# A change to a kernel

A Trainium2 kernel in raw Bass. Each change is traced through the code before it is run; then its result is given, and at the end why.

## The inputs

From the reference program:

~~~python
kernel_name = 'mk_decoder_preln_d1_seqx_r4_b736e5'
~~~

The reference program's inputs, by name, type and shape:

~~~text
x: float32 [16, 128, 256]
ctx_1024: float32 [16, 128, 256]
L0_attn_WQ: float32 [16, 16, 256]
L0_attn_WK: float32 [16, 16, 256]
L0_attn_WV: float32 [16, 16, 256]
L0_attn_WO: float32 [16, 256, 16]
L0_xattn_W_q: float32 [256, 256]
L0_xattn_b_q: float32 [256]
L0_xattn_W_k: float32 [256, 256]
L0_xattn_b_k: float32 [256]
L0_xattn_W_v: float32 [256, 256]
L0_xattn_b_v: float32 [256]
L0_xattn_W_o: float32 [256, 256]
L0_xattn_b_o: float32 [256]
L0_ffn_wqkv: float32 [2, 256, 1536]
L0_ffn_q_scale: float32 [2, 64]
L0_ffn_k_scale: float32 [2, 64]
L0_ffn_wo: float32 [2, 512, 256]
L0_ffn_ln_g: float32 [2, 256]
L0_ffn_ln_b: float32 [2, 256]
L0_ffn_w1: float32 [2, 256, 1364]
L0_ffn_b1: float32 [2, 1364]
L0_ffn_w2: float32 [2, 682, 256]
L0_ffn_b2: float32 [2, 256]
~~~

## The kernel

This version passes the check below. Parts that the changes do not touch are left out, as marked.

~~~python
from contextlib import ExitStack
from types import SimpleNamespace
import numpy as np
import concourse.bass as bass
from concourse import mybir
F32 = mybir.dt.float32
I32 = mybir.dt.int32
ALU = mybir.AluOpType
ACT = mybir.ActivationFunctionType
AX = mybir.AxisListType
P = 128
NS = 16
D = 256
KT = D // P
EPS = 1e-5
NORM_FLOOR = 1e-24
# ... lines 17 to 20 left out
HEADS = 8
DH = 64
INNER = HEADS * DH
HID = int(D * 4 * 2 / 3)
# ... lines 25 to 30 stand in the diff
    if isinstance(count, int) and count <= 0:
        return
    eng.wait_ge(sem, count)
def fewest(a, b):
# ... lines 35 to 48 stand in the diff
    dve.tensor_scalar(y.bitcast(I32), t.bitcast(I32), -1.0, RSQRT_MAGIC, ALU.mult, ALU.add).then_inc(sem, 1)
    for i in range(NEWTON):
        dve.wait_ge(sem, base + 2 + 3 * i)
        dve.scalar_tensor_tensor(t, y, -0.5, y, ALU.mult, ALU.mult).then_inc(sem, 1)
        dve.wait_ge(sem, base + 3 + 3 * i)
        dve.tensor_tensor(t, t, x, ALU.mult).then_inc(sem, 1)
        dve.wait_ge(sem, base + 4 + 3 * i)
        dve.scalar_tensor_tensor(y, t, 1.5, y, ALU.add, ALU.mult).then_inc(sem, 1)
def decoder_kernel(nc, a, out):
    with ExitStack() as ctx:
        def sb(name, shape, dt=F32):
            return ctx.enter_context(nc.sbuf_tensor(name, shape, dt))
        def sem(name):
            return ctx.enter_context(nc.semaphore(name))
        X = sb("X", [P, NS, D])
        Y = sb("Y", [P, NS, D])
        YS = sb("YS", [P, NS, P])
        bn = sb("bn", [P, 2, 6])
        mv = sb("mv", [P, NS, 2])
        vare = sb("vare", [P, NS])
        rstd = sb("rstd", [P, NS])
        nt = sb("nt", [P, NS])
# ... lines 71 to 92 left out
        qkb = [sb(f"qkb{i}", [P, 2, INNER]) for i in range(2)]
        qT = [sb(f"qT{i}", [P, 4, P]) for i in range(2)]
        kB = [sb(f"kB{i}", [P, 2, 8 * P]) for i in range(2)]
        own = sb("own", [P, 8])
        V = sb("V", [P, NS, INNER])
# ... lines 98 to 101 left out
        rsum = [sb(f"rsum{i}", [P, 16]) for i in range(2)]
        row = [sb(f"row{i}", [P, D]) for i in range(2)]
        mv1 = sb("mv1", [P, 2])
# ... lines 105 to 117 stand in the diff
        gate = [ob[:, i * GS * P:(i + 1) * GS * P] for i in range(2)]
        hid = rot_ab[:].rearrange("p a b -> p (a b)")[:, 0:FT * GS * P].rearrange("p (f n) -> p f n", f=FT)
        banks = [ctx.enter_context(nc.psum_tensor(f"bank{i}", [P, BANK], F32)) for i in range(8)]
# ... lines 121 to 128 left out
        def load(eng, s, dst, src):
            eng.dma_start(dst, src).then_inc(s, 16)
            n_loads[s.name] = n_loads.get(s.name, 0) + 16
        def load_mlp(eng, s, l):
            full = HID // P * P
            load(eng, s, w_1[:], a["w_1"][l])
            load(eng, s, w_2[:, 0:HID // P, :], a["w_2"][l, 0:full, :].rearrange("(f p) d -> p f d", p=P))
            load(eng, s, w_2[0:HID - full, HID // P, :], a["w_2"][l, full:HID, :])
        x_t = a["x"].rearrange("s t d -> t s d")
        with nc.Block() as block:
            @block.sync
            def _(sp):
                for i in range(4):
                    sp.dma_start(X[:, 4 * i:4 * i + 4, :], x_t[:, 4 * i:4 * i + 4, :]).then_inc(ld_x[i], 16)
# ... lines 143 to 147 left out
                load(sp, ld_const, own[:], a["c_own"])
# ... lines 149 to 152 left out
                for i, b in enumerate(("b_q", "b_k", "b_v", "b_o")):
                    load(sp, ld_cross, b_cross[:, i, :], a[b].broadcast_to([P, D]))
# ... lines 155 to 159 left out
                for l in range(DEPTH):
                    load(sp, ld_small, qks[:, l, 0, :], a["q_scale"][l:l + 1, :].broadcast_to([P, DH]))
                    load(sp, ld_small, qks[:, l, 1, :], a["k_scale"][l:l + 1, :].broadcast_to([P, DH]))
                    load(sp, ld_small, b_2[:, l, :], a["b2"][l:l + 1, :].broadcast_to([P, D]))
# ... lines 164 to 167 left out
            def _(dve):
                done = 0
                for half, (lo, hi) in enumerate(((0, 4), (4, NS))):
                    for s in range(lo, hi):
# ... lines 172 to 174 left out
                        dve.bn_stats(bn[:, 0, :], X[:, s, :]).then_inc(stat, 1)
# ... lines 176 to 179 left out
                    dve.tensor_scalar(vare[:, lo:hi], mv[:, lo:hi, 1], EPS, None, ALU.add).then_inc(stat, 1)
                    done += 1
                    dve.wait_ge(stat, done)
# ... lines 183 to 188 stand in the diff
            ln_b=ln_b, ln_g=ln_g, load_mlp=load_mlp, mask=mask, masked=masked, mv=mv, mv1=mv1,
            n_loads=n_loads, negmax=negmax, nt=nt, oT=oT, ob=ob, own=own, pT=pT, probs=probs, qT=qT,
            qkb=qkb, qks=qks, ra=ra, raw=raw, rb=rb, rec=rec, rn=rn, rot=rot, rots=rots, row=row,
            rstd=rstd, rsum=rsum, rt=rt, shift=shift, sq=sq, ss=ss, vare=vare, w_1=w_1, w_2=w_2,
# ... lines 193 to 202 left out
def attention(nc, m, kind, layer):
    a = m.a
    cross, local = kind == "cross", kind == "local"
    causal = not cross
    tag = f"{kind}{layer}_"
    heads, dh = (HEADS, DH) if local else (16, 16)
# ... lines 209 to 214 stand in the diff
    S = (S0, S1)
    WB = PJ1 if local else PJ0
    signals = {n: nc.alloc_semaphore(name=tag + n) for n in (
        "xn_ready", "xT_bank", "xT_ready", "projA", "projB", "evacA", "evacB", "qT_bank", "kT_bank",
        "qT_ready", "kT_ready", "quad_scores", "quad_negmax", "quad_probs", "quad_pT_bank", "quad_pT",
        "quad_out", "rec_ready", "o_ready", "oT_bank", "oT_ready", "wo_bank", "added", "stats",
# ... lines 221 to 227 stand in the diff
    KR = 2
    XR = 2 if local else 1
    ROT = 3
    qk_done = G.qk_ready if cross or local else G.evacA
    def key_blocks(par):
        return m.kB[par][:].rearrange("p a b -> p (a b)").rearrange("p (t c) -> p t c", t=OT_TILES)
    with nc.Block() as block:
        if cross:
# ... lines 236 to 241 stand in the diff
        if local and layer:
            @block.sync
            def _(sp):
# ... lines 245 to 248 left out
        def _(pe):
            w_in = m.w_qkv if local else m.w_cross if cross else m.w_self
            w_out = m.wo_loc if local else m.wo_cross if cross else m.wo_self
            def transpose_inputs(n, par):
                if not is_sample(n):
                    return
                pe.wait_ge(G.xn_ready, n + 1)
# ... lines 256 to 262 stand in the diff
                last.then_inc(G.xT_bank, 1)
            def project(bank, par, lo, n_cols, signal, tiles=0):
                for k in range(KT):
                    last = pe.matmul(bank[:, 0:n_cols], m.xT[par][:, tiles + k, :],
                                     w_in[:, k, lo:lo + n_cols], start=k == 0, stop=k == KT - 1)
                last.then_inc(signal, 1)
            def project_a(n, par):
                if not is_sample(n):
                    return
                pe.wait_ge(G.xT_ready, XR * (n + 1))
                if local:
                    wait(pe, G.evacC, n)
                else:
                    wait(pe, G.evacA, n)
                    wait(pe, G.added, n - 3)
                project(PJ0, par, 0, D if cross else 2 * D, G.projA)
            def project_b(n, par):
                if not is_sample(n):
                    return
                if not local:
# ... lines 283 to 289 stand in the diff
                    project(PJ1, par, D, 2 * D, G.projB, KT)
                else:
                    project(PJ1, par, 2 * D, D, G.projB)
            def project_c(n, par):
                if not local or not is_sample(n):
                    return
                pe.wait_ge(G.evacA, n + 1)
                project(PJ0, par, 2 * INNER, INNER, G.projC)
            def transpose_qk(n, par):
# ... lines 299 to 314 stand in the diff
                wait(pe, G.quad_masked if causal else G.quad_probs, s * NQ + q - 1)
                t, n_heads = (2 * q, 2) if local else (q // 2, QUAD)
                for i in range(QUAD // n_heads):
                    at = 0 if local else q % 2 * QUAD * P
                    last = pe.matmul(S[q % 2][:, i * n_heads * P:(i + 1) * n_heads * P], m.qT[par][:, t + i, :],
# ... lines 320 to 331 stand in the diff
                pe.wait_ge(G.quad_pT, s * NQ + q + 1)
                for j in range(QUAD):
                    h = QUAD * q + j
                    last = pe.matmul(OB[:, h * dh:(h + 1) * dh], m.pT[q % 2][:, j, :],
                                     m.V[:, s, h * dh:(h + 1) * dh], start=True, stop=True)
                last.then_inc(G.quad_out, 1)
            def transpose_out(n):
# ... lines 339 to 347 stand in the diff
                last.then_inc(G.oT_bank, 1)
            def project_out(n):
# ... lines 350 to 356 stand in the diff
                                     start=i == 0, stop=i == OT_TILES - 1)
                last.then_inc(G.wo_bank, 1)
            def shift_tokens(n, par):
# ... lines 360 to 367 stand in the diff
                pe.wait_ge(G.weights, 32)
# ... lines 369 to 421 stand in the diff
                if not is_sample(n):
                    return
                wait(dve, G.xT_bank, n - 1)
                if local and layer:
                    copy(m.xn[par][:], m.Y[:, n, :]).then_inc(G.xn_ready, 1)
                    return
                if local:
                    dve.tensor_scalar(m.Y[:, n, :], m.X[:, n, :], m.mv[:, n, 0:1], m.rstd[:, bass.ds(n, 1)],
                                      ALU.subtract, ALU.mult).then_inc(G.y_ready, 1)
                dve.tensor_scalar(m.xn[par][:], m.X[:, n, :], m.mv[:, n, 0:1], m.rstd[:, bass.ds(n, 1)],
                                  ALU.subtract, ALU.mult).then_inc(G.xn_ready, 1)
            def copy(out, in_):
                return dve.tensor_scalar(out, in_, 1.0, None, ALU.mult)
            def heads_of(ap):
                return ap.rearrange("p (h c) -> p h c", h=heads)
            def read_a(n, par):
                if local or not is_sample(n):
                    return
                dve.wait_ge(G.projA, n + 1)
                wait(dve, G.kT_bank, n - 1)
                if cross:
                    dve.tensor_tensor(m.qkb[par][:, 0, 0:D], PJ0[:, 0:D], m.b_cross[:, 0, :], ALU.add).then_inc(G.evacA, 1)
                else:
                    dve.tensor_copy(m.qkb[par][:, :, 0:D], PJ0[:].rearrange("p (w c) -> p w c", w=2)).then_inc(G.evacA, 1)
            def read_b(n, par):
                if not is_sample(n):
                    return
                if local:
                    rotate(n)
                    return
                dve.wait_ge(G.projB, n + 1)
                if cross:
                    dve.tensor_tensor(m.qkb[par][:, 1, 0:D], PJ1[:, 0:D], m.b_cross[:, 1, :], ALU.add).then_inc(G.qk_ready, 1)
                    dve.tensor_tensor(m.V[:, n, 0:D], PJ1[:, D:2 * D], m.b_cross[:, 2, :], ALU.add).then_inc(G.evacB, 1)
                else:
                    copy(m.V[:, n, 0:D], PJ1[:, 0:D]).then_inc(G.evacB, 1)
# ... lines 458 to 464 stand in the diff
                    return ap.rearrange("p w (h c) -> p w h c", h=heads)
                dve.tensor_tensor(split(m.ra), split(m.raw[:]), factor(0, 0, dh), ALU.mult).then_inc(G.rotated, 1)
# ... lines 467 to 484 stand in the diff
                src = S[q % 2][:].rearrange("p (h c) -> p h c", h=QUAD)
                if causal:
                    dve.tensor_tensor(m.masked[q % 2][:], src, m.mask[:].unsqueeze(1).broadcast_to([P, QUAD, P]),
                                      ALU.add).then_inc(G.quad_masked, 1)
                    dve.wait_ge(G.quad_masked, i + 1)
                    src = m.masked[q % 2][:]
                dve.tensor_reduce(m.negmax[q % 2][:], src, AX.X, ALU.max, negate=True).then_inc(G.quad_negmax, 1)
            def normalise(n, par):
                if not is_sample(n):
                    return
                dve.wait_ge(G.quad_out, (n + 1) * NQ)
                wait(dve, G.o_ready, n)
                dve.reciprocal(m.rec[:, 0:heads], m.rsum[par][:, 0:heads]).then_inc(G.rec_ready, 1)
                dve.wait_ge(G.rec_ready, n + 1)
                wait(dve, G.oT_bank, n)
                dve.tensor_tensor(m.ob[:, 0:width].rearrange("p (h c) -> p h c", h=heads),
                                  heads_of(OB[:, 0:width]),
                                  m.rec[:, 0:heads].unsqueeze(2).broadcast_to([P, heads, dh]),
                                  ALU.mult).then_inc(G.o_ready, 1)
            def statistics(n, pieces, kept, source):
# ... lines 505 to 508 left out
                copy(kept, source).then_inc(G.kept, 1)
                dve.bn_aggr(m.mv1[:], m.bn[:, 0:len(pieces), :].rearrange("p a b -> p (a b)")).then_inc(G.aggregated, 1)
                dve.wait_ge(G.aggregated, n + 1)
                copy(m.mv[:, n, :], m.mv1[:]).then_inc(G.mv_kept, 1)
            def add_back(n, par):
                if not is_sample(n):
                    return
                dve.wait_ge(G.wo_bank, n + 1)
                R = m.Y if local else m.X
# ... lines 518 to 522 left out
                dve.tensor_tensor(row[:], WB[:, 0:D], R[:, n, :], ALU.add).then_inc(G.added, 1)
                dve.wait_ge(G.added, n + 1)
                if local:
                    copy(R[:, n, :], row[:]).then_inc(G.y_kept, 1)
                    return
                if cross:
                    dve.tensor_tensor(row[:], row[:], m.b_cross[:, 3, :], ALU.add).then_inc(G.biased, 1)
                    dve.wait_ge(G.biased, n + 1)
                statistics(n, (row[:],), R[:, n, :], row[:])
            def shifted_stats(n, par):
                if not local or not is_sample(n):
                    return
                dve.wait_ge(G.shifted, n + 1)
                statistics(n, (m.row[par][:, 0:P], TR1[:, 0:P]), m.YS[:, n, :], TR1[:, 0:P])
            if cross or (local and not layer):
                dve.tensor_scalar(m.vare[:], m.mv[:, :, 1], EPS, None, ALU.add).then_inc(G.start, 1)
                dve.wait_ge(G.start, 1)
                rsqrt(dve, m.rstd[:], m.vare[:], m.nt[:], G.start, 1)
                dve.wait_ge(G.start, 1 + RSQRT_OPS)
            if cross:
                dve.wait_ge(m.ld_cross, m.n_loads[m.ld_cross.name])
            if local:
                if not layer:
                    dve.wait_ge(m.ld_small, m.n_loads[m.ld_small.name])
                for w in range(2):
                    sc = m.qks[:, layer, w, :]
                    dve.tensor_tensor(m.rots[:, w, 0, :], m.rot[:, w, 0, :], sc, ALU.mult).then_inc(G.scaled, 1)
                    for t in range(2):
                        lo, hi = t * dh // 2, (t + 1) * dh // 2
                        other = sc[:, (1 - t) * dh // 2:(2 - t) * dh // 2]
                        dve.tensor_tensor(m.rots[:, w, 1, lo:hi], m.rot[:, w, 1, lo:hi], other,
                                          ALU.mult).then_inc(G.scaled, 1)
                dve.wait_ge(G.scaled, 6)
# ... lines 556 to 621 stand in the diff
                if not is_sample(n):
                    return
                act.wait_ge(G.xT_bank, n + 1)
                wait(act, G.projC if local else G.projB, n - 1)
                src = TR0[:, 0:nT * P].rearrange("p (t c) -> p t c", t=nT)
                if not local:
                    act.copy(m.xT[par][:, 0:nT, :], src).then_inc(G.xT_ready, 1)
                    return
                act.copy(m.xT[par][:, 1, 1:P], src[:, 1, 0:P - 1]).then_inc(G.xT_ready, 1)
                act.copy(m.xT[par][:, 0, :], src[:, 0, :]).then_inc(G.xT_ready, 1)
            def read_qT(n, par):
                if not is_sample(n):
                    return
                act.wait_ge(G.qT_bank, n + 1)
                wait(act, G.quad_scores, (n - 1) * NQ)
                act.activation(m.qT[par][:, 0:OT_TILES, :],
                               TR0[:, 0:width].rearrange("p (t c) -> p t c", t=OT_TILES), ACT.Copy,
                               scale=1.0 if local else 0.25).then_inc(G.qT_ready, 1)
            def square(n, which):
                if not is_sample(n):
                    return
                act.wait_ge(G.projB if which else G.projA, n + 1)
                wait(act, G.rotated, ROT * n)
                wait(act, G.sumsq, n)
                done = G.evacB if which else G.evacA
                act.copy(m.raw[:, which, :], (PJ1 if which else PJ0)[:]).then_inc(done, 1)
# ... lines 648 to 658 stand in the diff
                if q == 0:
                    wait(act, G.rec_ready, s - 1)
# ... lines 661 to 667 left out
            def read_oT(n):
                if not is_sample(n):
                    return
                act.wait_ge(G.oT_bank, n + 1)
                wait(act, G.wo_bank, n)
                act.copy(m.oT[:, 0:OT_TILES, :],
                         TR1[:, 0:width].rearrange("p (t c) -> p t c", t=OT_TILES)).then_inc(G.oT_ready, 1)
            if local:
# ... lines 676 to 727 stand in the diff
def mlp(nc, m, layer, out):
    GS = m.GS
    NG = NS // GS
# ... lines 731 to 733 left out
    signals = {n: nc.alloc_semaphore(name=tag + n) for n in (
        "start", "hn_ready", "hT_bank", "hT_ready", "tile_in", "gate_ready", "hid_ready", "out_bank",
        "biased", "added", "stored")}
    G = SimpleNamespace(**signals)
    NORMS = 2 * GS
    A, GB, W2B, TB = m.banks[0:2], m.banks[2:4], m.banks[4:6], m.banks[6]
    def over_groups(eng, body):
        body(0)
        with eng.Fori(1, NG - 1, 1) as i:
            body(i)
        body(NG - 1)
    def is_group(i):
        return not isinstance(i, int) or i < NG
    with nc.Block() as block:
        @block.tensor
        def _(pe):
# ... lines 750 to 761 left out
            def body(i):
                pe.wait_ge(G.hT_ready, KT * (i + 1))
                for f, (lo, nf) in enumerate(TILES):
                    wait(pe, G.hid_ready, i * FT + f - 1)
                    for bank, at in ((GB[f % 2], HID + lo), (A[f % 2], lo)):
# ... lines 767 to 771 left out
                wait(pe, G.added, GS * i)
                for f, (lo, nf) in enumerate(TILES):
# ... lines 774 to 778 left out
            over_groups(pe, body)
        @block.scalar
        def _(act):
            def body(i):
                for f, (lo, nf) in enumerate(TILES):
                    act.wait_ge(G.tile_in, i * FT + f + 1)
                    wait(act, G.hid_ready, i * FT + f - 1)
                    act.activation(m.gate[f % 2][0:nf, :], GB[f % 2][0:nf, 0:N], ACT.Gelu,
                                   bias=m.b_1[0:nf, layer, 1, f:f + 1]).then_inc(G.gate_ready, 1)
            over_groups(act, body)
        @block.vector
        def _(dve):
            def normed(i):
                if not is_group(i):
                    return
                wait(dve, G.hT_bank, i)
                for gs in range(GS):
                    for k, src in enumerate((m.Y, m.YS)):
                        s = i * GS + gs
                        dve.tensor_scalar(m.hn[:, gs, k * P:(k + 1) * P], src[:, s, 0:P], m.mv[:, s, 0:1],
                                          m.rstd[:, bass.ds(s, 1)], ALU.subtract, ALU.mult).then_inc(G.hn_ready, 1)
            def read_hT(i):
# ... lines 801 to 804 left out
                for k in range(KT):
                    dve.tensor_scalar(m.hT[:, k, :].rearrange("p (g c) -> p g c", g=GS),
                                      TB[:].rearrange("p (g k c) -> p k g c", g=GS, k=KT)[:, k],
                                      m.ln_g[:, layer, k:k + 1], m.ln_b[:, layer, k:k + 1],
                                      ALU.mult, ALU.add).then_inc(G.hT_ready, 1)
            dve.tensor_scalar(m.vare[:], m.mv[:, :, 1], EPS, None, ALU.add).then_inc(G.start, 1)
            dve.wait_ge(G.start, 1)
            rsqrt(dve, m.rstd[:], m.vare[:], m.nt[:], G.start, 1)
            dve.wait_ge(G.start, 1 + RSQRT_OPS)
            normed(0)
            read_hT(0)
            normed(1)
            def body(i):
                for f, (lo, nf) in enumerate(TILES):
                    dve.wait_ge(G.gate_ready, i * FT + f + 1)
                    wait(dve, G.out_bank, i)
                    dve.scalar_tensor_tensor(m.hid[0:nf, f, :], A[f % 2][0:nf, 0:N], m.b_1[0:nf, layer, 0, f:f + 1],
                                             m.gate[f % 2][0:nf, :], ALU.add, ALU.mult).then_inc(G.hid_ready, 1)
                read_hT(i + 1)
                normed(i + 2)
                dve.wait_ge(G.out_bank, i + 1)
                dve.wait_ge(G.biased, (1 + final) * (i + 1))
                for gs in range(GS):
                    s = i * GS + gs
                    dve.tensor_tensor(m.Y[:, s, :], W2B[gs][:, 0:D], m.Y[:, s, :], ALU.add).then_inc(G.added, 1)
            body(0)
            with dve.Fori(1, NG - 2, 1) as i:
                body(i)
            body(NG - 2)
            body(NG - 1)
        @block.gpsimd
        def _(pool):
            def body(i):
                pool.wait_ge(G.hn_ready, NORMS * (i + 1))
                y = m.Y[:, bass.ds(i * GS, GS), :]
                pool.tensor_tensor(y, y, m.b_2[:, layer, :].unsqueeze(1).broadcast_to([P, GS, D]),
                                   ALU.add).then_inc(G.biased, 1)
                if final:
                    pool.wait_ge(G.biased, 2 * i + 1)
                    pool.tensor_tensor(y, y, m.X[:, bass.ds(i * GS, GS), :], ALU.add).then_inc(G.biased, 1)
            over_groups(pool, body)
        if final:
            @block.sync
            def _(sp):
                def body(i):
                    sp.wait_ge(G.added, GS * (i + 1))
                    sp.dma_start(out.rearrange("s t d -> t s d")[:, bass.ds(i * GS, GS), :],
                                 m.Y[:, bass.ds(i * GS, GS), :]).then_inc(G.stored, 16)
# ... lines 853 to 906 left out
~~~

## The check

Each version is built for the chip and then run in the instruction-level simulator with its race detector on. The run must end, and the outputs must be finite and agree with the reference within bounds. A version can fail by a data race, a semaphore race, a deadlock, NaN or inf, wrong values, a read of memory that it has not written, or a refusal by the build. The simulator fills memory that was never written with NaN and refuses most reads of bytes that still belong to an earlier tile.

## Change 1, to the kernel above

~~~diff
--- before.py
+++ after.py
@@ -25,6 +25,7 @@
 FT = -(-HID // P)
 TILES = [(i * P, min(P, HID - i * P)) for i in range(FT)]
 RSQRT_MAGIC = float(0x5F3759DF)
+RSQRT_MAGIC_OF_HALF = float(0x5F3759DF - 0x400000)
 NEWTON = 3
 RSQRT_OPS = 2 + 3 * NEWTON
 def wait(eng, sem, count):
@@ -35,14 +36,16 @@
     return min(a, b) if isinstance(a, int) else a
 def is_sample(n):
     return not isinstance(n, int) or 0 <= n < NS
+AHEAD, BEHIND = 2, 3
+LOOP_FROM = 4
 def over_samples(eng, body):
-    body(0, 0)
-    body(1, 1)
-    with eng.Fori(1, NS // 2 - 1) as pair:
+    for s in range(-AHEAD, LOOP_FROM):
+        body(s, s % 2)
+    with eng.Fori(LOOP_FROM // 2, NS // 2 - 1) as pair:
         body(pair * 2, 0)
         body(pair * 2 + 1, 1)
-    body(NS - 2, 0)
-    body(NS - 1, 1)
+    for s in range(NS - 2, NS + BEHIND):
+        body(s, s % 2)
 def rsqrt(dve, y, x, t, sem, base):
     dve.tensor_scalar(t.bitcast(I32), x.bitcast(I32), 1, None, ALU.logical_shift_right).then_inc(sem, 1)
     dve.wait_ge(sem, base + 1)
@@ -105,13 +108,14 @@
         rec = sb("rec", [P, 16])
         ob = sb("ob", [P, INNER])
         oT = sb("oT", [P, INNER // P, P])
+        three_halves = sb("three_halves", [P, 16])
         raw = sb("raw", [P, 2, INNER])
         sq = sb("sq", [P, 2, INNER])
         rot_ab = sb("rot_ab", [P, 4, INNER])
         ra, rb = rot_ab[:, 0:2, :], rot_ab[:, 2:4, :]
-        ss = sb("ss", [P, 16])
-        rn = sb("rn", [P, 16])
-        rt = sb("rt", [P, 16])
+        ss = [sb(f"ss{i}", [P, 16]) for i in range(2)]
+        rn = [sb(f"rn{i}", [P, 16]) for i in range(2)]
+        rt = [sb(f"rt{i}", [P, 16]) for i in range(2)]
         GS = 2
         hn = sq[:, 0, :].rearrange("p (g d) -> p g d", g=GS)
         hT = sq[:, 1, :].rearrange("p (k n) -> p k n", k=KT)
@@ -183,6 +187,7 @@
                     rsqrt(dve, rstd[:, lo:hi], vare[:, lo:hi], nt[:, lo:hi], rs0, half * RSQRT_OPS)
                 dve.wait_ge(rs0, 2 * RSQRT_OPS)
         m = SimpleNamespace(
+            three_halves=three_halves,
             GS=GS, V=V, X=X, Y=Y, YS=YS, a=a, b_1=b_1, b_2=b_2, b_cross=b_cross, banks=banks, bn=bn,
             cx=cx, gate=gate, hT=hT, hid=hid, hn=hn, ident=ident, kB=kB, ld_const=ld_const,
             ld_cross=ld_cross, ld_loc=ld_loc, ld_mlp=ld_mlp, ld_self=ld_self, ld_small=ld_small,
@@ -209,6 +214,8 @@
     per_tile = P // dh
     width = heads * dh
     NQ = heads // QUAD
+    LAG = 2
+    OUT = 2 if local else 1
     OT_TILES = width // P
     nT = 2 * KT if cross else KT
     PJ0, PJ1, TR0, TR1, S0, S1, PTB, OB = m.banks
@@ -221,7 +228,7 @@
         "aggregated", "mv_kept", "kept", "start",
         *(["quad_masked"] if causal else []),
         *(["qk_ready", "ctx0", "ctx1", "biased"] if cross else []),
-        *(["qk_ready", "projC", "evacC", "squared", "rotated", "sumsq", "clipped", "rsq", "rotsum",
+        *(["qk_ready", "projC", "evacC", "squared", "rotated", "sumsq", "clipped", "halved", "seeded", "newton", "rotsum",
            "shifted", "y_kept", "scaled", "y_ready", "half_shifted", "zeroed", "weights"] if local else []))}
     G = SimpleNamespace(**signals)
     ctx_in = (G.ctx0, G.ctx1) if cross else None
@@ -236,6 +243,8 @@
             @block.sync
             def _(sp):
                 def body(s, par):
+                    if not is_sample(s):
+                        return
                     wait(sp, G.xT_bank, s - 1)
                     sp.dma_start(m.cx[par][:], a["ctx"][s]).then_inc(ctx_in[par], 16)
                 over_samples(sp, body)
@@ -256,7 +265,7 @@
                 if cross:
                     pe.wait_ge(ctx_in[par], (n - par) * 8 + 16)
                 wait(pe, G.xT_ready, XR * n)
-                wait(pe, G.qT_ready, n - 1)
+                wait(pe, G.qT_ready, n)
                 for i in range(nT):
                     src = m.xn[par] if i < KT else m.cx[par]
                     last = pe.transpose(TR0[:, i * P:(i + 1) * P], src[:, i % KT * P:(i % KT + 1) * P], m.ident[:])
@@ -283,7 +292,7 @@
                     wait(pe, G.evacB, n)
                 else:
                     wait(pe, G.evacB, n)
-                    wait(pe, G.added, n - 3)
+                    wait(pe, G.added, n - 4)
                     project(PJ1, par, INNER, INNER, G.projB)
                     return
                 if cross:
@@ -299,16 +308,20 @@
                 if not is_sample(n):
                     return
                 pe.wait_ge(qk_done, n + 1)
-                wait(pe, G.xT_ready, XR * fewest(n + 2, NS))
+                wait(pe, G.xT_ready, XR * (n + 1))
                 for i in range(OT_TILES):
                     last = pe.transpose(TR0[:, i * P:(i + 1) * P], m.qkb[par][:, 0, i * P:(i + 1) * P], m.ident[:])
                 last.then_inc(G.qT_bank, 1)
-                wait(pe, G.oT_ready, n - 1)
                 wait(pe, G.kT_ready, KR * n)
+                wait(pe, G.oT_ready, n - OUT - 1)
+                if local:
+                    wait(pe, G.kept, n - 4)
                 for i in range(OT_TILES):
                     last = pe.transpose(TR1[:, i * P:(i + 1) * P], m.qkb[par][:, 1, i * P:(i + 1) * P], m.ident[:])
                 last.then_inc(G.kT_bank, 1)
             def scores(s, par, q):
+                if not is_sample(s):
+                    return
                 if q == 0:
                     pe.wait_ge(G.qT_ready, s + 1)
                     pe.wait_ge(G.kT_ready, KR * (s + 1))
@@ -320,12 +333,16 @@
                                      key_blocks(par)[:, t + i, at:at + n_heads * P], start=True, stop=True)
                 last.then_inc(G.quad_scores, 1)
             def transpose_probs(s, q):
+                if not is_sample(s):
+                    return
                 pe.wait_ge(G.quad_probs, s * NQ + q + 1)
                 wait(pe, G.quad_pT, s * NQ + q)
                 for j in range(QUAD):
                     last = pe.transpose(PTB[:, j * P:(j + 1) * P], m.probs[q % 2][:, j, :], m.ident[:])
                 last.then_inc(G.quad_pT_bank, 1)
             def attend(s, q):
+                if not is_sample(s):
+                    return
                 if q == 0:
                     pe.wait_ge(G.evacC if local else G.evacB, s + 1)
                     wait(pe, G.o_ready, s)
@@ -339,9 +356,9 @@
                 if not is_sample(n):
                     return
                 pe.wait_ge(G.o_ready, n + 1)
-                wait(pe, G.kT_ready, KR * fewest(n + 2, NS))
+                wait(pe, G.kT_ready, KR * fewest(n + OUT + 2, NS))
                 if local:
-                    wait(pe, G.kept, n)
+                    wait(pe, G.kept, n - 1)
                 wait(pe, G.oT_ready, n)
                 for i in range(OT_TILES):
                     last = pe.transpose(TR1[:, i * P:(i + 1) * P], m.ob[:, i * P:(i + 1) * P], m.ident[:])
@@ -350,7 +367,7 @@
                 if not is_sample(n):
                     return
                 pe.wait_ge(G.oT_ready, n + 1)
-                wait(pe, G.evacB if local else G.evacA, fewest(n + 4, NS))
+                wait(pe, G.evacB if local else G.evacA, fewest(n + OUT + AHEAD + 1, NS))
                 wait(pe, G.added, n)
                 for i in range(OT_TILES):
                     last = pe.matmul(WB[:, 0:D], m.oT[:, i, :], w_out[:, i, :],
@@ -360,8 +377,7 @@
                 if not local or not is_sample(n):
                     return
                 pe.wait_ge(G.added, n + 1)
-                wait(pe, G.kT_ready, KR * fewest(n + 3, NS))
-                wait(pe, G.oT_ready, fewest(n + 1, NS))
+                wait(pe, G.oT_ready, fewest(n + 2, NS))
                 pe.matmul(TR1[:, 0:P], m.shift[:], m.row[par][:, P:D], start=True, stop=True).then_inc(G.shifted, 1)
             pe.wait_ge(m.ld_const, m.n_loads[m.ld_const.name])
             if local and layer:
@@ -369,53 +385,34 @@
             else:
                 ld = m.ld_loc if local else m.ld_cross if cross else m.ld_self
                 pe.wait_ge(ld, m.n_loads[ld.name])
-            for n in range(2):
-                transpose_inputs(n, n)
-                project_a(n, n)
-                project_b(n, n)
-                project_c(n, n)
-            transpose_qk(0, 0)
             def body(s, par):
-                nxt = s + 2
+                nxt = s + AHEAD
                 for q in range(NQ):
                     scores(s, par, q)
-                    if q > 0:
-                        before = (s, q - 1)
-                    else:
-                        before = (s - 1, NQ - 1)
-                    exists = q > 0 or is_sample(s - 1)
-                    if exists:
-                        transpose_probs(*before)
-                    if local:
-                        if q == 0:
-                            shift_tokens(s - 2, par)
-                            transpose_inputs(nxt, par)
-                            project_a(nxt, par)
-                        else:
-                            transpose_out(s - 1)
-                            project_b(nxt, par)
-                            project_c(nxt, par)
-                            transpose_qk(s + 1, 1 - par)
-                            project_out(s - 1)
+                    before = (s, q - LAG) if q >= LAG else (s - 1, NQ + q - LAG)
+                    transpose_probs(*before)
+                    if local and q == 0:
+                        transpose_qk(s + 1, 1 - par)
+                        transpose_inputs(nxt, par)
+                        transpose_out(s - 2)
+                        project_a(nxt, par)
+                    elif local:
+                        shift_tokens(s - 3, 1 - par)
+                        project_b(nxt, par)
+                        project_c(nxt, par)
+                        project_out(s - 2)
                     elif q == 0:
+                        transpose_qk(s + 1, 1 - par)
                         transpose_inputs(nxt, par)
                     elif q == 1:
-                        transpose_out(s - 1)
                         project_a(nxt, par)
                     elif q == 2:
                         project_b(nxt, par)
+                        transpose_out(s - 1)
+                    else:
                         project_out(s - 1)
-                    else:
-                        transpose_qk(s + 1, 1 - par)
-                    if exists:
-                        attend(*before)
+                    attend(*before)
             over_samples(pe, body)
-            transpose_probs(NS - 1, NQ - 1)
-            attend(NS - 1, NQ - 1)
-            shift_tokens(NS - 2, 0)
-            transpose_out(NS - 1)
-            project_out(NS - 1)
-            shift_tokens(NS - 1, 1)
         @block.vector
         def _(dve):
             def normed(n, par):
@@ -458,7 +455,7 @@
             def rotate(n):
                 dve.wait_ge(G.evacA, n + 1)
                 dve.wait_ge(G.evacB, n + 1)
-                wait(dve, G.qk_ready, n)
+                wait(dve, G.rotsum, n)
                 def factor(kind, lo, hi):
                     return m.rots[:, :, kind, lo:hi].unsqueeze(2).broadcast_to([P, 2, heads, hi - lo])
                 def split(ap):
@@ -467,18 +464,25 @@
                 for lo, hi in ((0, dh // 2), (dh // 2, dh)):
                     dve.tensor_tensor(split(m.rb)[:, :, :, lo:hi], split(m.raw[:])[:, :, :, dh // 2 - lo:dh - lo],
                                       factor(1, lo, hi), ALU.mult).then_inc(G.rotated, 1)
-            def norms(n):
+            def norms(n, par):
                 if not local or not is_sample(n):
                     return
+                ss, rn, rt = m.ss[par], m.rn[par], m.rt[par]
+                wait(dve, G.qk_ready, n - 1)
                 dve.wait_ge(G.squared, 2 * n + 2)
-                dve.tensor_reduce(m.ss[:], m.sq[:].rearrange("p w (h c) -> p (w h) c", h=heads), AX.X,
+                dve.tensor_reduce(ss[:], m.sq[:].rearrange("p w (h c) -> p (w h) c", h=heads), AX.X,
                                   ALU.add).then_inc(G.sumsq, 1)
                 dve.wait_ge(G.sumsq, n + 1)
-                dve.tensor_scalar(m.ss[:], m.ss[:], NORM_FLOOR, None, ALU.max).then_inc(G.clipped, 1)
+                dve.tensor_scalar(ss[:], ss[:], NORM_FLOOR, 0.5, ALU.max, ALU.mult).then_inc(G.clipped, 1)
                 dve.wait_ge(G.clipped, n + 1)
-                wait(dve, G.qk_ready, n)
-                rsqrt(dve, m.rn[:], m.ss[:], m.rt[:], G.rsq, n * RSQRT_OPS)
+                dve.tensor_scalar(rt[:].bitcast(I32), ss[:].bitcast(I32), 1, None,
+                                  ALU.logical_shift_right).then_inc(G.halved, 1)
+                dve.wait_ge(G.halved, n + 1)
+                dve.tensor_scalar(rn[:].bitcast(I32), rt[:].bitcast(I32), -1.0, RSQRT_MAGIC_OF_HALF,
+                                  ALU.mult, ALU.add).then_inc(G.seeded, 1)
             def quad_max(s, q):
+                if not is_sample(s):
+                    return
                 i = s * NQ + q
                 dve.wait_ge(G.quad_scores, i + 1)
                 wait(dve, G.quad_probs, i - 1)
@@ -556,66 +560,55 @@
             if local and not layer:
                 for i in range(2):
                     dve.memset(m.kB[i][:], 0.0).then_inc(G.start, 1)
-                dve.wait_ge(G.start, 3 + RSQRT_OPS)
+                dve.memset(m.three_halves[:], 1.5).then_inc(G.start, 1)
+                dve.wait_ge(G.start, 4 + RSQRT_OPS)
             if causal or cross:
                 dve.wait_ge(m.ld_const, m.n_loads[m.ld_const.name])
-            for n in range(2):
-                normed(n, n)
-            for n in range(2):
-                read_a(n, n)
-                read_b(n, n)
-                norms(n)
-                if local:
-                    dve.wait_ge(G.projC, n + 1)
-                    copy(m.V[:, n, :], PJ0[:]).then_inc(G.evacC, 1)
-            def read_kT(n, par):
+            def read_kT(n, par, part):
                 if not is_sample(n):
                     return
                 dve.wait_ge(G.kT_bank, n + 1)
                 wait(dve, G.quad_scores, (n - 1) * NQ)
                 if local:
-                    for i in range(2):
-                        lo, hi = i * dh, (i + 1) * dh
-                        dve.tensor_copy(key_blocks(par)[lo:hi, :, i * P:(i + 1) * P],
-                                        TR1[lo:hi, :].rearrange("p (t c) -> p t c", t=4)).then_inc(G.kT_ready, 1)
+                    lo, hi = part * dh, (part + 1) * dh
+                    dve.tensor_copy(key_blocks(par)[lo:hi, :, part * P:(part + 1) * P],
+                                    TR1[lo:hi, :].rearrange("p (t c) -> p t c", t=4)).then_inc(G.kT_ready, 1)
                 else:
-                    for t in range(2):
-                        dve.tensor_tensor(m.kB[par][:, t, :].rearrange("p (h c) -> p h c", h=8),
-                                          TR1[:, t * P:(t + 1) * P].unsqueeze(1).broadcast_to([P, 8, P]),
-                                          m.own[:].unsqueeze(2).broadcast_to([P, 8, P]), ALU.mult).then_inc(G.kT_ready, 1)
-            read_kT(0, 0)
+                    dve.tensor_tensor(m.kB[par][:, part, :].rearrange("p (h c) -> p h c", h=8),
+                                      TR1[:, part * P:(part + 1) * P].unsqueeze(1).broadcast_to([P, 8, P]),
+                                      m.own[:].unsqueeze(2).broadcast_to([P, 8, P]), ALU.mult).then_inc(G.kT_ready, 1)
+            def read_c(n):
+                if not is_sample(n):
+                    return
+                dve.wait_ge(G.projC, n + 1)
+                copy(m.V[:, n, :], PJ0[:]).then_inc(G.evacC, 1)
             def body(s, par):
-                nxt = s + 2
-                normed(nxt, par)
+                nxt = s + AHEAD
                 for q in range(NQ):
+                    if q == 0 and local:
+                        normalise(s - 2, par)
+                    if q == 0:
+                        normed(nxt, par)
+                    if q == 2:
+                        normalise(s - 1, 1 - par)
                     quad_max(s, q)
-                    if local:
-                        if q == 0:
-                            read_a(nxt, par)
-                            shifted_stats(s - 2, par)
-                            normalise(s - 1, 1 - par)
-                        else:
-                            read_b(nxt, par)
-                            if is_sample(nxt):
-                                dve.wait_ge(G.projC, nxt + 1)
-                                copy(m.V[:, nxt, :], PJ0[:]).then_inc(G.evacC, 1)
-                            read_kT(s + 1, 1 - par)
-                            norms(nxt)
-                            add_back(s - 1, 1 - par)
-                    elif q == 0:
-                        normalise(s - 1, 1 - par)
-                    elif q == 1:
+                    if q < 2 and not local:
+                        read_kT(s + 1, 1 - par, q)
+                    if local and q == 0:
+                        for part in range(2):
+                            read_kT(s + 1, 1 - par, part)
+                    elif local:
+                        shifted_stats(s - 3, 1 - par)
+                        read_b(nxt, par)
+                        read_c(nxt)
+                        norms(nxt, par)
+                        add_back(s - 2, par)
+                    elif q == 2:
                         read_a(nxt, par)
-                    elif q == 2:
+                    elif q == 3:
                         read_b(nxt, par)
                         add_back(s - 1, 1 - par)
-                    else:
-                        read_kT(s + 1, 1 - par)
             over_samples(dve, body)
-            shifted_stats(NS - 2, 0)
-            normalise(NS - 1, 1)
-            add_back(NS - 1, 1)
-            shifted_stats(NS - 1, 1)
         @block.scalar
         def _(act):
             def read_xT(n, par):
@@ -648,11 +641,15 @@
                 act.wait_ge(done, n + 1)
                 act.activation(m.sq[:, which, :], m.raw[:, which, :], ACT.Square).then_inc(G.squared, 1)
             def read_pT(s, q):
+                if not is_sample(s):
+                    return
                 i = s * NQ + q
                 act.wait_ge(G.quad_pT_bank, i + 1)
                 wait(act, G.quad_out, i - 1)
                 act.copy(m.pT[q % 2][:], PTB[:].rearrange("p (h c) -> p h c", h=QUAD)).then_inc(G.quad_pT, 1)
             def exponentials(s, par, q):
+                if not is_sample(s):
+                    return
                 i = s * NQ + q
                 act.wait_ge(G.quad_negmax, i + 1)
                 wait(act, G.quad_pT_bank, i - 1)
@@ -676,52 +673,48 @@
                 for i in range(2):
                     act.memzero(m.xT[i][:, 1, 0:1]).then_inc(G.zeroed, 1)
                 act.wait_ge(G.zeroed, 2)
-            for n in range(2):
-                read_xT(n, n)
-                if local:
-                    square(n, 0)
-                    square(n, 1)
-            read_qT(0, 0)
             def body(s, par):
-                nxt = s + 2
+                nxt = s + AHEAD
                 for q in range(NQ):
-                    if q > 0:
-                        read_pT(s, q - 1)
-                    elif is_sample(s - 1):
-                        read_pT(s - 1, NQ - 1)
+                    read_pT(*((s, q - LAG) if q >= LAG else (s - 1, NQ + q - LAG)))
+                    if q == 0:
+                        read_qT(s + 1, 1 - par)
+                        read_xT(nxt, par)
+                        if local:
+                            read_oT(s - 2)
+                    exponentials(s, par, q)
                     if local:
-                        if q == 0:
-                            read_xT(nxt, par)
-                            exponentials(s, par, q)
-                            square(nxt, 0)
-                        else:
-                            read_oT(s - 1)
-                            exponentials(s, par, q)
-                            square(nxt, 1)
-                            read_qT(s + 1, 1 - par)
-                    else:
-                        if q == 0:
-                            read_xT(nxt, par)
-                        elif q == 1:
-                            read_oT(s - 1)
-                        exponentials(s, par, q)
-                        if q == 3:
-                            read_qT(s + 1, 1 - par)
+                        square(nxt, q)
+                    elif q == 2:
+                        read_oT(s - 1)
             over_samples(act, body)
-            read_pT(NS - 1, NQ - 1)
-            read_oT(NS - 1)
         if local:
             @block.gpsimd
             def _(pool):
                 def finish(n, par):
+                    if not is_sample(n):
+                        return
+                    qk = m.qkb[par][:]
+                    ss, y, t = m.ss[par][:], m.rn[par][:], m.rt[par][:]
+                    wait(pool, G.kT_bank, n - 1)
                     pool.wait_ge(G.rotated, ROT * (n + 1))
-                    pool.tensor_tensor(m.ra, m.ra, m.rb, ALU.add).then_inc(G.rotsum, 1)
-                    wait(pool, G.kT_bank, n - 1)
-                    pool.wait_ge(G.rsq, (n + 1) * RSQRT_OPS)
+                    pool.tensor_tensor(qk, m.ra, m.rb, ALU.add).then_inc(G.rotsum, 1)
+                    pool.wait_ge(G.seeded, n + 1)
+                    step = n * 4 * NEWTON
+                    for i in range(NEWTON):
+                        if i:
+                            pool.wait_ge(G.newton, step + 4 * i)
+                        pool.tensor_tensor(t, y, y, ALU.mult).then_inc(G.newton, 1)
+                        pool.wait_ge(G.newton, step + 4 * i + 1)
+                        pool.tensor_tensor(t, t, ss, ALU.mult).then_inc(G.newton, 1)
+                        pool.wait_ge(G.newton, step + 4 * i + 2)
+                        pool.tensor_tensor(t, m.three_halves[:], t, ALU.subtract).then_inc(G.newton, 1)
+                        pool.wait_ge(G.newton, step + 4 * i + 3)
+                        pool.tensor_tensor(y, y, t, ALU.mult).then_inc(G.newton, 1)
+                    pool.wait_ge(G.newton, step + 4 * NEWTON)
                     pool.wait_ge(G.rotsum, n + 1)
-                    pool.tensor_tensor(m.qkb[par][:].rearrange("p w (h c) -> p (w h) c", h=heads),
-                                       m.ra.rearrange("p w (h c) -> p (w h) c", h=heads),
-                                       m.rn[:].unsqueeze(2).broadcast_to([P, 2 * heads, dh]),
+                    split = qk.rearrange("p w (h c) -> p (w h) c", h=heads)
+                    pool.tensor_tensor(split, split, y.unsqueeze(2).broadcast_to([P, 2 * heads, dh]),
                                        ALU.mult).then_inc(G.qk_ready, 1)
                 over_samples(pool, finish)
     release(nc, signals)
~~~

### Trace

1. Hunks in order.
- Constants: `RSQRT_MAGIC_OF_HALF`.
- `over_samples`: runs -2..3 unrolled, `Fori` 2..6 pairs (s = 4..13), then 14..18.
- Buffers: `three_halves`; `ss`, `rn`, `rt` become pairs, also in `m`.
- `LAG`, `OUT`; semaphores `halved`, `seeded`, `newton` replace `rsq`.
- ctx load: guard.
- PE: changed waits on TR0, TR1, PJ1, WB; prologue and tail removed; body reordered.
- DVE: `rotate` waits `rotsum`; `norms` keeps only the seed; `read_kT` split; `read_c` new; memset of `three_halves`; body reordered.
- ACT: body reordered.
- Pool: sum goes to `qkb`, Newton runs on Pool.

2. Trip coverage. Local NQ = 8/4 = 2, others 16/4 = 4. At s = -2 only `nxt` = 0 is real, and -2 % 2 = 0 and -1 % 2 = 1 give the right parities. In the `Fori`, s is 4..13, so s-3 ≥ 1 and s+2 ≤ 15: every unguarded register index is a real sample. At s = 18 the shift handles 15. With LAG 2 the local slots are (s-1,0) and (s-1,1); the others are (s-1,2), (s-1,3), (s,0), (s,1). All quads are drained by s = 16. Each helper called with an outside index has an `is_sample` guard, `read_pT`, `attend`, `quad_max` and `finish` included.

3. TR0. Is it free at `transpose_qk(s+1)`? The last writer was `transpose_inputs(s+1)`; `wait(pe, G.xT_ready, XR * (n + 1))` with n = s+1 covers that read. `transpose_inputs(s+2)` then waits `qT_ready` ≥ s+2, which is `read_qT(s+1)`. ACT issues `read_qT(s+1)` ahead of `read_xT(s+2)`, matching PE order. Closed.

4. TR1, local. PE order in body s is k-transpose(s+1), out-transpose(s-2), shift(s-3).
- k-transpose, n = s+1: `oT_ready` ≥ n-2-1 = s-2 covers sample s-3, and `kept` ≥ s-3 covers shift s-4; both are the last from body s-1.
- out-transpose, n = s-2: `kT_ready` ≥ 2(s+2) covers both parts of s+1; `kept` ≥ s-3.
- shift, n = s-3: the removed `kT_ready` wait is carried by the preceding out-transpose on PE; `oT_ready` ≥ s-1 covers s-2.
At s = 18 no out-transpose comes before shift(15). Is shift(14) already read? `pe.wait_ge(G.added, n + 1)` = 16 needs `add_back(15)`, issued after `shifted_stats(14)` in DVE body 17. The Trainium skill's PSUM page says the Vector queue is strict FIFO, and `shifted_stats(14)` also holds at `aggregated` before proceeding. `kept` is issued before that aggregation, so the bank is free.

5. TR1, other kinds. k-transpose(s+1) waits `oT_ready` ≥ s-1, covering s-2. Out-transpose(s-1), n = s-1, waits `kT_ready` ≥ 2(s+2); the two `read_kT` parts run at q = 0 and 1, ahead of `normalise` at q = 2.

6. Projection banks. Local project_b(s+2): `evacB` ≥ s+2 and `added` ≥ s-2; the last WB use was project_out(s-3). project_out(s-2) needs `evacB` ≥ n+5 = s+3, which is sample s+2, projected earlier in the same q. Others: project_a waits `added` ≥ s-1, covering s-2; project_out(s-1) waits `evacA` ≥ n+4 = s+3. At the end `fewest` caps these at 16, exactly what is produced. PJ0 local alternates through `evacA` and `evacC`, unchanged.

7. Quads, i = s*NQ+q. scores(i) waits for consumption of i-2; exponentials(i) wait `quad_pT_bank` ≥ i-1, so transposition of i-2 is finished, and PE performs that directly after scores(i). `read_pT(i-2)` waits `quad_out` ≥ i-3, covering i-4, the prior owner of that `pT` slot. `attend(s-1,0)` waits `o_ready` ≥ s-1, supplied by `normalise(s-2)` at the start of DVE body s. `rsum[par]` reuse is held by `rec_ready` ≥ s-1, the same normalise. Nothing circular.

8. Full local body as a deadlock test, s = 4. DVE: normalise(2) needs attend(2,1) from PE body 3; normed(6); max(4,0); read_kT(5). PE: scores(4,0), tp(3,0), tqk(5) needing `qk_ready` 6. Pool finish(5) needs `seeded` 6 from norms(5), DVE body 3. tin(6) needs ACT read_qT(5); tout(2); project_a(6); attend(3,0). ACT: read_pT(3,0), read_qT(5), read_xT(6), read_oT(2), exponentials(4,0), square(6,0). PE q1: project_c waits `evacA` 7, supplied by square(6,0), which does not wait on PE q1. rotate(6) waits `rotsum` 6, i.e. finish(5) sum; that waits `kT_bank` 4, from body 2. norms(6) waits `qk_ready` 5. add_back(2) follows project_out(2), whose `evacB` 7 comes from square(6,1), after max(4,1). It proceeds.

9. Other kinds: q1 project_a; q2 read_a; q2 project_b; read_oT(s-1) after exponentials(s,2); q3 project_out waits both. `read_a(s+2)` waits `kT_bank` ≥ s+1, freeing `qkb[par]` of sample s. No cycle.

10. Pool arithmetic. `ss` holds h = x/2. bits(h)>>1 is (bits(x)>>1) - 0x400000, and the constant is lowered by 0x400000, so the seed equals the old one up to fp32 rounding. Newton y(1.5 - h y²) matches `1.5 - t`. The floor gives h = 5e-25, y² about 1e24: finite in fp32. Rotation sum before scaling equals the earlier product.

11. Pool hazards. Could a Newton step read stale partitions? Each dependent step waits `newton` at step+4i+1, +2, +3 and the next trip +4i; the final one waits 12(n+1). The scale waits `rotsum`. `qkb[par]` is written after `kT_bank` ≥ n-1, so sample n-2 was transposed; its q transposes precede on PE. `ss/rn/rt[par]` reuse by norms(n) waits `qk_ready` ≥ n-1. `ra`, `rb` rewriting waits `rotsum` ≥ n. Pool operands are all SBUF, fp32, equal shapes [P,16] or [P,2,512], so the PSUM ban is not touched.

12. `three_halves`: memset in layer 0, start total 1 + 11 + 2 + 1 = 15 = `4 + RSQRT_OPS`. DVE waits for it before any `seeded`, and Pool reads after `seeded`; layer 1 reuses it. SBUF grows by 256 bytes per partition; the total cannot be formed.

13. `row[par]`: add_back(s-2) rewrites the row of s-4, whose shift was awaited by shifted_stats(s-4) in body s-1. Lines 518-522 are left out; the relation add_back(n) after shifted_stats(n-1) is unchanged. ctx waits: (n-par)*8+16 still matches the per-parity counts.

14. Weighing: no fault is found. The riskiest access is shift(n) into TR1 without its own `kT_ready` wait; `wait(pe, G.kT_ready, KR * fewest(n + OUT + 2, NS))` ahead of it on PE closes it. Residual doubt lies in the unprinted lines and SBUF total. The forecast is a pass.

Verdict before the run: it passes the check (chance of passing: 88 in 100).

### Result

The version passed the check.

## Why change 1 passed

A near version deadlocked:

~~~text
DeadlockException: Deadlock detected!
simulate(): machine quiescent with 15 timeline(s) still parked — deadlock:
  Core 0: PE waits for ACT, ACT waits for PE.
  The program has branches, so an instruction said to be still to come may never run.
  Core 0: PE is stuck at I-4151 (Matmult, kernel.py:320): local0_oT_ready (Sem132) is 0 and must be >= 1. ACT I-5465 (TensorCopy, kernel.py:670) would add 1, but comes 3 instructions after I-5461, where ACT is stuck; 7 more instructions would add to it.
[cut]
~~~

From that version to this one:

~~~diff
--- before.py
+++ after.py
@@ -314,7 +314,7 @@
                 last.then_inc(G.qT_bank, 1)
                 wait(pe, G.kT_ready, KR * n)
-                wait(pe, G.oT_ready, n - 2)
+                wait(pe, G.oT_ready, n - OUT - 1)
                 if local:
-                    wait(pe, G.kept, n - 3)
+                    wait(pe, G.kept, n - 4)
                 for i in range(OT_TILES):
                     last = pe.transpose(TR1[:, i * P:(i + 1) * P], m.qkb[par][:, 1, i * P:(i + 1) * P], m.ident[:])
~~~

The easiest place to break is the pair of TR1 waits before the local k-transpose, because PE now issues `transpose_qk(s + 1)` at q = 0 of the body, right after `scores` and `transpose_probs`, ahead of `transpose_out(s - 2)` and `shift_tokens(s - 3)`. The code decides the case: PE's own order puts the wait before the work that would satisfy it.

With OUT = 2 and n = s + 1, `wait(pe, G.oT_ready, n - OUT - 1)` asks for s - 2, which body s - 1 supplied through `transpose_out(s - 3)`. `wait(pe, G.kept, n - 4)` asks for s - 3, supplied after `shift_tokens(s - 4)` in the same body.

The near version had `n - 2`. At s = 2, n = 3 it needs `oT_ready` ≥ 1, exactly the message's "is 0 and must be >= 1". `transpose_out(0)` stands later in that PE body. ACT must pass `read_xT(4)` before `read_oT(0)`, and `transpose_inputs(4)` is also behind PE's wait; that this is where I-5461 stands is likely, since the message does not name its semaphore.

The near `kept` wait, `n - 3`, asks for s - 2, which needs `shift_tokens(s - 3)` from later in body s. By the code it would close a second cycle; the run stopped before that, so this is not run. For the other kinds OUT = 1, and `n - OUT - 1` equals the near version's `n - 2`.

The trace in hindsight. The forecast was right. Step 4 decided it: it computes s - 2 and s - 3 for the k-transpose and finds both "the last from body s-1", which is the margin the near version lacked.

Step 7 places `normalise(s - 2)` "at the start of DVE body s" for all kinds. That holds for the local kind alone: in the others `normalise(s - 1, 1 - par)` runs at q = 2, so `normalise(s - 2)` runs in body s - 1, ahead of `attend(s - 1, 0)` at q = 2 of PE body s - 1. The conclusion stands.

Step 11 has one false detail: Pool operands of "equal shapes [P,16] or [P,2,512]". The last multiply views `qkb` as [P,16,64] and broadcasts `y` to that shape.

Step 8 lists only `qk_ready` 6 for tqk(5); its `oT_ready` ≥ 2 and `kept` ≥ 1 rest on step 4. Step 13 leans on left-out lines for `row`, and step 12 leaves the SBUF total open. The pass settles both doubts for the build and simulator; no chip run is shown.

To carry over. When a software pipeline's lag grows or a transpose moves ahead of other users of its PSUM bank, compute for each wait which earlier use supplies it, and check that this use precedes the wait in the same engine's order.
